# A change to a kernel

A Trainium2 kernel in raw Bass. Each change is traced through the code before it is run; then its result is given, and at the end why.

## The inputs

From the reference program:

~~~python
kernel_name = 'mk_adaln_attn_ffn_d2_seqx_r8_0fa919'
~~~

The reference program's inputs, by name, type and shape:

~~~text
x: float32 [16, 128, 128]
cond_8: float32 [16, 8]
L0_cond_skill_gate: float32 [8, 128, 512]
L0_cond_skill_up: float32 [8, 128, 512]
L0_cond_skill_down: float32 [8, 512, 128]
L0_cond_shared_gate: float32 [128, 512]
L0_cond_shared_up: float32 [128, 512]
L0_cond_shared_down: float32 [512, 128]
L0_attn_key_in: float32 [256, 4, 128]
L0_attn_value_in: float32 [256, 4, 128]
L0_attn_ln_g: float32 [128]
L0_attn_ln_b: float32 [128]
L0_attn_Wu: float32 [256, 128]
L0_attn_bu: float32 [256]
L0_attn_Wv: float32 [256, 128]
L0_attn_bv: float32 [256]
L0_attn_Wb: float32 [128, 128]
L0_attn_bb: float32 [128]
L0_attn_qqw: float32 [128]
L0_attn_qqb: float32 [128]
L0_attn_qkw: float32 [128]
L0_attn_qkb: float32 [128]
L0_attn_lqw: float32 [128]
L0_attn_lqb: float32 [128]
L0_attn_lkw: float32 [128]
L0_attn_lkb: float32 [128]
L0_attn_Wo: float32 [128, 256]
L0_attn_bo: float32 [128]
L0_attn_w_rel: float32 [127]
L0_cond2_W_base: float32 [128, 128]
L0_cond2_b_base: float32 [128]
L0_cond2_As: float32 [8, 16, 128]
L0_cond2_Bs: float32 [8, 128, 16]
L0_ffn_w_gate: float32 [384, 128]
L0_ffn_w_up: float32 [384, 128]
L0_ffn_w_down: float32 [128, 384]
L1_cond_weight: float32 [8, 128, 128]
L1_cond_mask: float32 [128, 128]
L1_cond_bias: float32 [128]
L1_attn_weight_q: float32 [128, 128]
L1_attn_weight_k: float32 [128, 128]
L1_attn_weight_v: float32 [128, 128]
L1_attn_theta: float32 [128]
L1_cond2_W_up: float32 [8, 256, 128]
L1_cond2_b_up: float32 [8, 256]
L1_cond2_W_gate: float32 [8, 256, 128]
L1_cond2_b_gate: float32 [8, 256]
L1_cond2_W_down: float32 [8, 128, 256]
L1_cond2_b_down: float32 [8, 128]
L1_ffn_sim_matrix: float32 [128, 16]
L1_ffn_gates: float32 [16]
L1_ffn_q_proj: float32 [16, 128, 128]
L1_ffn_k_proj: float32 [16, 128, 128]
L1_ffn_v_proj: float32 [16, 128, 128]
L1_ffn_o_proj: float32 [16, 128, 128]
~~~

## The kernel

This version passes the check below. Parts that the changes do not touch are left out, as marked.

~~~python
from contextlib import ExitStack
import numpy as np
import concourse.bass as bass
from concourse import mybir
F32 = mybir.dt.float32
F16 = mybir.dt.float16
BF16 = mybir.dt.bfloat16
I32 = mybir.dt.int32
I16 = mybir.dt.int16
U16 = mybir.dt.uint16
ALU = mybir.AluOpType
ACT = mybir.ActivationFunctionType
X_AX = mybir.AxisListType.X
NB, S, D = 16, 128, 128
# ... lines 15 to 39 left out
LANES = [
# ... lines 41 to 43 left out
    (("mean", 4), ("vvmm", 4), ("turn0", 1), ("turnw0", 1), ("qkvmm", 12)),
    (("varmm", 4), ("ppmm", 4), ("logits", 4), ("turnw", 3), ("scores", 4)),
# ... lines 46 to 48 left out
    (("ret_a", 1), ("fw_hi", 3), ("wbot", 8), ("l16", 4), ("sig_gates", 1), ("sigmoid", 4), ("sig_top", 2), ("gated16", 3), ("z", 4), ("x5", 4), ("qv_out", 8)),
    (("aw_hi", 1), ("xn_hi", 4), ("sig16", 5), ("vv", 4), ("sqr", 4), ("exp", 16)),
    (("route_exp", 2), ("theta", 1), ("q_sh", 4), ("sq", 4), ("rt_exp", 3), ("ptt", 4)),
    (("x_hi", 4), ("wt16", 1), ("wts0", 1), ("wts", 3), ("ot_hi", 3)),
    (("gated", 48), ("weff", 4), ("sin", 32), ("fw_lo", 3), ("k", 4), ("g", 8), ("x1", 4), ("l_max", 4), ("l_lo", 4),
     ("ff_max", 24), ("gate16", 4), ("gated_ff", 5), ("ot_ff", 4), ("o_lo", 12), ("x2", 4), ("pp", 4), ("w2", 2), ("weighed", 64), ("zw", 16)),
    (("xg", 4), ("kadd", 4), ("l_hi", 4), ("gated16_0", 1), ("o_max", 4), ("o_hi", 12), ("x4", 4), ("zlo", 64)),
    (("q", 4), ("sn", 1), ("part_max", 5), ("x3_lo", 4), ("rs", 4)),
    (("cent", 4), ("whole_max", 5), ("z_lo", 4), ("nm", 8)),
    (("const", 2), ("sh_lo", 2), ("sim_sq", 1), ("ffs", 4), ("k_out", 4)),
    (("x_lo", 4), ("xq", 4), ("quant", 12), ("ot_lo", 3)),
    (("route", 30), ("router", 114), ("rw", 3), ("done", 4)),
# ... lines 61 to 74 left out
    def wait_ge(self, name, value):
        of, begin = home(name)
        if self.met.get(of, 0) < begin + value:
            self.met[of] = begin + value
            self.e.wait_ge(self.by_home(of), begin + value)
# ... lines 80 to 82 left out
    def next(self):
        self.n += 1
        return self.sems(self.name)
def program(nc, A, out):
    with ExitStack() as ctx:
# ... lines 88 to 90 left out
        def S(name):
            of, begin = home(name)
            assert begin >= newest.get(of, 0), name
            newest[of] = begin
            raised[name] = raised.get(name, 0) + 1
            return by_home(of)
# ... lines 97 to 100 left out
        BK = [ctx.enter_context(nc.psum_tensor(f"bk{i}", [128, 512], F32)) for i in range(8)]
# ... lines 102 to 121 left out
        FW16 = sb("FW16", [128, 2, 9, 128], F16)
# ... lines 123 to 132 left out
        EIX = sb("EIX", [128, 2, 16], I32)
# ... lines 134 to 183 left out
                ex[6:6] = [("var", g - 1, 0)]
                ex[4:4] = [("mean", g - 1, 0)]
            if g == 3:
                ex[3:3] = [("rs", 1, 0)]
                ex[2:2] = [("rs", 0, 0)]
            order += ex
        NU = len(order)
        SPLITS = {1: (0,), 2: (1, 2), 3: (3,), 4: (4, 5), 5: (6,), 6: (7, 8), 7: (9,), 8: (10, 11), 9: (12,), 10: (13, 14), 11: (15,)}
        real = [k for k in range(NU) if order[k][0] in ("sh", "ex")]
        idx = {k: u for u, k in enumerate(real)}
        UNITS = len(real)
        SHARED, NS = 16, len(slots)
        FULL = 12
        def slot(u):
            n = u - SHARED
            i = n % NS
            return slots[i], f"gx{i}", n // NS + (2 if i < 8 - STAGES else 1 if i < STAGES else 0) + 1
        def spent(u):
            return ("down", u + 1) if u < FULL else ("h_lo", u - FULL + 1)
        def pair(k):
            return BK[2 * (k % 3)], BK[2 * (k % 3) + 1]
        def pair_free(k):
            kind, a, _ = order[k]
            return {"mean": ("cent", a + 1), "var": ("var", a + 1), "rs": ("xg", a + 1)}.get(kind) or ("gated", idx[k] + 1)
# ... lines 208 to 214 stand in the diff
        SNT = sm(21)
        SIG = sm(22)
        BSW = big(4)
        _, U0, U1, BASE, _, QQ = (big(j) for j in range(6))
        XF = X16[:, :, :].rearrange("p a n -> p (a n)").bitcast(F32)
        QK = XF
        VT = WK[:, :, :].rearrange("p a n -> p (a n)").rearrange("p (t f) -> p t f", t=16)
        U = [U0, U1]
        xnv = [XH[:, h, :].rearrange("p (m t) -> p t m", t=16) for h in range(2)]
        qqv = QQ.rearrange("p (m t) -> p t m", t=16)
        qkv = QK.rearrange("p (m t) -> p t m", t=16)
        KT = BASE.rearrange("p (t n) -> p t n", t=16)
        PROJ = {"base": (512, "bb", BASE), "u0": (0, "bu0", U0), "u1": (128, "bu1", U1)}
        LT = XF
        MX = QS
        SLW = RQ[:, 4:5]
        U2 = RQ[:, 5:6]
        U3 = RQ[:, 6:7]
        P16 = RB[:, :].bitcast(F16).rearrange("p (h n) -> p h n", h=2)
        L16 = QT[:, 0:1024].bitcast(I16)
        LH = [WK[:, 0, 1024 * i:1024 * i + 1024].bitcast(F16) for i in range(2)]
        UP = [big(j) for j in range(3)]
        GT = [big(j) for j in range(3, 6)]
        G16 = [WK[:, 0, 0:1024].bitcast(I16), WK[:, 0, 1024:2048].bitcast(I16), WK[:, 1, 0:1024].bitcast(I16)]
        S16 = [WK[:, 1, 1024:2048].bitcast(U16), QT[:, 0:1024].bitcast(U16), QT[:, 1024:2048].bitcast(U16)]
        U16Q = [RC[:, 1024 * j:1024 * j + 1024].bitcast(I16) for j in range(3)]
        OH = [[UP[j][:, 1024 * i:1024 * i + 1024].bitcast(F16) for i in range(2)] for j in range(3)]
        pieces = [(0, slice(0, 1024)), (0, slice(1024, 2048)), (1, slice(0, 2048)), (2, slice(0, 2048))]
        GALL = WK[:, :, :].rearrange("p a n -> p (a n)")[:, 0:3072].bitcast(I16)
        FOLD = [GALL, PK0T[:, 0:1536].bitcast(I16), WEFF[:, 0:768].bitcast(I16), WEFF[:, 768:1152].bitcast(I16), WEFF[:, 1152:1344].bitcast(I16)]
        GTOP, STOP, S16TOP = QS[:, 36:37], QS[:, 37:38], QS[:, 38:39].bitcast(U16)[:, 0:1]
        pieces_s = [(0, slice(0, 1024)), (0, slice(1024, 2048)), (1, slice(0, 2048)), (2, slice(0, 1024)), (2, slice(1024, 2048))]
        def rq(i):
            return RQ[:, i:i + 1]
        C2W = [WEFF[:, CE * i:CE * i + CE] for i in range(2)] + [PK0T[:, CE * i:CE * i + CE] for i in range(2)]
        C2W += [STG[:, i // 2, CE * (i % 2):CE * (i % 2) + CE] for i in range(4)] + [RC[:, CE * i:CE * i + CE] for i in range(8)]
        X3H, Z3H = (big(i).bitcast(F16).rearrange("p (c h n) -> p c h n", c=4, h=2) for i in (0, 1))
        PT, VV = big(2), big(3)
        ATT16 = [AW16[:, 0, 256 + 128 * h:384 + 128 * h] for h in range(2)]
        WV16 = [AW16[:, h, 512:640] for h in range(2)]
        X5 = big(4)
        HALVED = (12, 13, 14, 15, 4, 5, 6, 7)
        GU = {b: (QT if b < 8 else RC)[:, 512 * (b % 4):512 * (b % 4) + 512] for b in HALVED}
        GU16 = {b: C2W[b][:, 0:512].bitcast(F16).rearrange("p (h n) -> p h n", h=2) for b in HALVED}
        X4H = {c: big(5)[:, 512 * c:512 * c + 512].bitcast(F16).rearrange("p (h n) -> p h n", h=2) for c in (1, 3)}
        SU = [WK[:, 0, 256 * i:256 * i + 256] for i in range(3)]
        HG = [WK[:, 1, 256 * i:256 * i + 256] for i in range(3)]
        XSQ = big(0)
# ... lines 263 to 269 stand in the diff
        wd = [nc.dram_tensor(f"expert_weights{c}", (16, 512), F32, kind="Internal") for c in range(4)]
        ID16 = AW16[:, 0, 0:128]
        W2 = AW16[:, 0, 128:256].rearrange("p (t e) -> p t e", e=32)
        WT16 = AW16[0:32, 1, 0:512]
        SEL = FW16[0:32, :, :, :].rearrange("p a k n -> p (a k n)")[:, 0:2048]
        def r16(i):
            o = 768 + 256 * (i % 5)
            return WK[:, i // 5, o:o + 256].rearrange("p (t e) -> p t e", e=16)
        RW = r16(6)
        QP, KP, VS = big(0), big(1), big(2)
        OT16 = big(3).bitcast(F16).rearrange("p (h n) -> p h n", h=2)
        ZB = big(5)
        zf = [ZB[:, 512 * i:512 * i + 512] for i in range(4)]
        ZH = X16[:, :, :].rearrange("p a (r n) -> p r a n", n=512)
        PP = WK[:, 0, :]
        PTT = X5
        NM, SS, RS = (sm(31 + i) for i in range(3))
        NI, LAG = 64, 3
        attention = {16 * c + LAG + 16 + d: (c, i) for c in range(3) for i, d in enumerate((0, 2, 4, 1))}
        attention[60] = (3, 3)
        plan = {}
        for c in range(3):
            for n in range(16):
                plan.setdefault(16 * c + LAG + 21 + n, []).append((c, n // 4, n % 4))
        STEPS = NI + LAG
        groups = [x for k in sorted(plan) for x in plan[k]]
        WO = WEFF[:, :]
        BK_T = (BK[0], BK[1], BK[2], BK[5])
# ... lines 298 to 304 stand in the diff
            return BK[(0, 1)[e1] if e1 < 2 else 6 + e1 % 2]
        def tensor(e):
            q = Eng(e, by_home)
            q.wait_ge("const", 1)
            for _ in range(14):
                e.matmul(BK[7][:, 0:128], ONES[:, :], ONES[:, :], start=True, stop=True)
            q.wait_ge("x_hi", 1)
            for _ in range(4):
                e.matmul(BK[7][:, 0:128], ONES[:, :], ONES[:, :], start=True, stop=True)
            def up(k):
                kind, a, j = order[k]
                u = idx[k]
                if k >= 3:
                    q.wait_ge(*pair_free(k - 3))
                if kind == "sh":
                    q.wait_ge("sh_lo", j // 2 + 1)
                    q.wait_ge("x_lo", a + 1)
                else:
                    w, sem, fills = slot(u)
                    w = w.bitcast(F16)
                    q.wait_ge(sem, 16 * fills)
                    q.wait_ge("x_lo", 4)
                for half, bank in enumerate(pair(k)):
                    if kind == "sh":
                        for n, (wp, xp) in enumerate(PASSES):
                            o = wp * 1536 + 384 * j + 128 * half
                            t = e.matmul(bank[:, :], W16[:, o:o + 128], X16[:, xp, cc(a)], start=(n == 0), stop=(n == 2))
                    else:
                        for jj in range(4):
                            for n, (wp, xp) in enumerate(PASSES):
                                o = 1536 * wp + 512 * half + 128 * jj
                                t = e.matmul(bank[:, bb_(jj)], w[:, o:o + 128], X16[:, xp, bb_(a)], start=(n == 0), stop=(n == 2))
                t.then_inc(S("up"), 1)
            def down(k):
# ... lines 339 to 341 left out
                bank = BK[6 + g % 2]
                if u < FULL:
# ... lines 344 to 347 left out
                    t = e.matmul(bank[:, :], SHW[:, o:o + 128], hf[u % 3], start=(j == 0), stop=(j == 3), skip_group_check=True)
                elif kind == "sh":
# ... lines 350 to 352 left out
                    for n, (wp, xp) in enumerate(PASSES):
                        o = wp * 1536 + 384 * j + 256
                        t = e.matmul(bank[:, :], W16[:, o:o + 128], H16[:, u % 3, xp, :], start=(j == 0 and n == 0), stop=(j == 3 and n == 2), skip_group_check=True)
                else:
# ... lines 357 to 360 left out
                    for jj in range(4):
                        for n, (wp, xp) in enumerate(PASSES):
                            o = 1536 * wp + 1024 + 128 * jj
                            t = e.matmul(bank[:, bb_(a % 4)], w[:, o:o + 128], H16[:, u % 3, xp, bb_(jj)], start=(j == 0 and jj == 0 and n == 0), stop=(j == 1 and jj == 3 and n == 2), skip_group_check=True)
                t.then_inc(S("down"), 1)
            def mean(c, bank):
                q.wait_ge("const", 2)
                q.wait_ge("q", c + 1)
                e.matmul(bank[:, :], ONESK[:, :], QT[:, cc(c)], start=True, stop=True).then_inc(S("mean"), 1)
            def var(c, bank):
                q.wait_ge("sq", c + 1)
                for i in range(4):
                    t = e.matmul(bank[:, i:i + 1], SQ[:, bb_(4 * c + i)], ONESK[:, 0:1], start=True, stop=True)
                if c == 2:
                    q.wait_ge("prep", PREP["sn"])
                    t = e.matmul(bank[:, 16:32], ONES[:, :], sm(20), start=True, stop=True)
                t.then_inc(S("varmm"), 1)
            def rstd(c, bank):
                q.wait_ge("diag", c + 1)
                e.matmul(bank[:, :], ONES[:, :], SQ[:, cc(c)], start=True, stop=True).then_inc(S("rstd"), 1)
# ... lines 381 to 494 left out
            for _ in range(11):
                e.matmul(BK[6][:, :], FW16[:, 0, 0, :], FW16[:, 0, 0:4, :], start=True, stop=True)
            for p in range(24):
# ... lines 498 to 504 left out
                for n, (wp, xp) in enumerate(PASSES):
                    t = e.matmul(BK[p % 7][:, :], FW16[:, wp, 3 * wi + j, :], LH[xp][:, cc(c)], start=(n == 0), stop=(n == 2))
# ... lines 507 to 510 left out
            for _ in range(8):
                e.matmul(BK[6][:, :], FW16[:, 0, 0, :], FW16[:, 0, 0:4, :], start=True, stop=True)
            quant_turn(4)
            for _ in range(6):
                e.matmul(BK[6][:, :], FW16[:, 0, 0, :], FW16[:, 0, 0:4, :], start=True, stop=True)
            for j in range(3):
                for c in range(4):
# ... lines 518 to 521 left out
                    for n, (wp, xp) in enumerate(PASSES):
                        t = e.matmul(BK[c][:, :], FW16[:, wp, 6 + j, :], OH[j][xp][:, cc(c)], start=(j == 0 and n == 0), stop=(j == 2 and n == 2))
# ... lines 524 to 531 left out
            def zmm(c):
                q.wait_ge("x3", c + 1)
                q.wait_ge("mix_lo", 2)
                q.wait_ge(*(("z_lo", c) if c else ("x2", 1)))
# ... lines 536 to 547 left out
            def ppmm(c):
                q.wait_ge("z_lo", c + 1)
                q.wait_ge(*(("pp", c) if c else ("x2", 3)))
# ... lines 551 to 554 left out
            def x4mm(c):
                q.wait_ge("vv", c + 1)
                q.wait_ge("pp", c + 1)
                q.wait_ge(*(("x4", c) if c else ("x2", 4)))
                for i in range(4):
                    t = e.matmul(BK[3][:, bb_(i)], VV[:, bb_(4 * c + i)], PT[:, bb_(4 * c + i)], start=True, stop=True)
                t.then_inc(S("x4mm"), 1)
            def mlp_up(b):
                if b in HALVED:
                    q.wait_ge("c2_lo", HALVED.index(b) + 1)
                    q.wait_ge("x4_lo", b // 8 + 1)
                else:
                    q.wait_ge(f"c2w{b}", 16)
                    q.wait_ge("x4", b // 4 + 1)
                q.wait_ge(*(("hid", 2 * (b - 1)) if b >= 2 else ("x3_lo", 3 + b)))
                for i in range(4):
                    if b in HALVED:
                        for n, (wp, xp) in enumerate(PASSES):
                            t = e.matmul(BK[6 + b % 2][:, bb_(i)], GU16[b][:, wp, bb_(i)], X4H[b // 4][:, xp, bb_(b % 4)], start=(n == 0), stop=(n == 2))
                    else:
                        t = e.matmul(BK[6 + b % 2][:, bb_(i)], C2W[b][:, bb_(i)], XT[:, bb_(b)], start=True, stop=True)
                t.then_inc(S("mlp_up"), 1)
            def mlp_down(b):
                q.wait_ge("hid", 2 * (b + 1))
                q.wait_ge(f"c2w{b}", 32 if b in HALVED else 16)
                if b % 4 == 0:
                    q.wait_ge(*(("x3_lo", 1 + b // 4) if b < 8 else ("x5", b // 4 - 1)))
                for i in range(2):
# ... lines 583 to 592 stand in the diff
                for t_ in range(4 * c, 4 * c + 4):
                    t = e.matmul(bank[:, 256 + t_:257 + t_], XSQ[:, bb_(t_)], ONES[:, 0:1], start=True, stop=True)
# ... lines 595 to 601 stand in the diff
            def spread_weights(e1):
                q.wait_ge("sel", 16)
                q.wait_ge("wt16", 1)
                q.wait_ge(*(("router", ROUTER) if e1 == 0 else ("wt16", 1) if e1 == 1 else ("hid", 32) if e1 < 4 else ("weighed", e1 - 1)))
                e.matmul(bank_w(e1)[:, :], SEL[:, bb_(e1)], WT16, start=True, stop=True).then_inc(S("spread"), 1)
            for job, n in ((x3mm, 0), (x3mm, 1), (x3mm, 2), (zmm, 0), (vvmm, 0), (x3mm, 3), (zmm, 1), (vvmm, 1), (ppmm, 0), (vvmm, 2), (zmm, 2),
                           (ppmm, 1), (x4mm, 0), (vvmm, 3), (zmm, 3), (ppmm, 2), (x4mm, 1), (mlp_up, 0), (ppmm, 3), (mlp_up, 1), (x4mm, 2),
                           (mlp_up, 2), (mlp_down, 0), (mlp_up, 3), (mlp_down, 1), (x4mm, 3)):
                job(n)
# ... lines 611 to 636 stand in the diff
                    for i, (wp, xp) in enumerate(SPLIT):
                        wo = (m * 16 + e1) * 128
                        t = e.matmul(BK[m][:, :], P16[:, wp, wo:wo + 128], ZH[:, n % 4, xp, :], start=(e1 == 0 and i == 0), stop=(e1 == 15 and i == 2))
                    if e1 == 15:
                        t.then_inc(S("qkvmm"), 1)
                if e1 == 0 and c:
                    q.wait_ge("qv_out", 2 * c)
                wo = (32 + e1) * 128
                for b in range(4):
                    for i, (wp, xp) in enumerate(SPLIT):
                        t = e.matmul(BK[2][:, bb_(b)], ZH[:, n % 4, xp, bb_(b)], P16[:, wp, wo:wo + 128], start=(e1 == 0 and b == 0 and i == 0), stop=(e1 == 15 and b == 3 and i == 2), skip_group_check=True)
                if e1 == 15:
                    t.then_inc(S("qkvmm"), 1)
                else:
                    t.then_inc(S("prod_q"), 1)
            def attend(c, i):
                if i == 0:
                    q.wait_ge("qv_out", 2 * c + 1)
                    q.wait_ge("k_out", c + 1)
                    q.wait_ge(*(("ot_lo", c) if c else ("wts", 1)))
                    for b in range(4):
                        t = e.matmul(BK[4][:, bb_(b)], QP[:, bb_(4 * c + b)], KP[:, bb_(4 * c + b)], start=True, stop=True)
                    t.then_inc(S("scores"), 1)
                elif i == 1:
                    q.wait_ge("turned", c + 1)
                    for b in range(4):
                        q.wait_ge("exp", 4 * c + (b + 1 if c == 3 else 4))
                        t = e.transpose(BK[5][:, bb_(b)], PP[:, bb_(4 * c + b)], pk1("ident"))
                    t.then_inc(S("pttmm"), 1)
                elif i == 2:
                    q.wait_ge("ptt", c + 1)
                    q.wait_ge("qv_out", 2 * c + 2)
                    for b in range(4):
                        t = e.matmul(BK[4][:, bb_(b)], VS[:, bb_(4 * c + b)], PTT[:, bb_(4 * c + b)], start=True, stop=True)
                    t.then_inc(S("otmm"), 1)
                else:
                    q.wait_ge(*((("ptt", c), ("wts", 3))[c == 0]))
                    for b in range(4):
                        t = e.transpose(BK[5][:, bb_(b)], XT[:, bb_(4 * c + b)], pk1("ident"))
                    t.then_inc(S("xtmm"), 1)
            def output(n):
                c, b, g = groups[n]
                q.wait_ge("ot_lo", c + 1)
                q.wait_ge(*(("acc", 4 * (n - 2)) if n >= 3 else ("wts", 3)))
                for i, (wp, xp) in enumerate(PASSES):
                    t = e.matmul(bank_o(n)[:, :], OT16[:, xp, bb_(4 * c + b)], P16[:, wp, 6144 + 512 * g:6656 + 512 * g], start=(i == 0), stop=(i == 2))
                t.then_inc(S("prod_o"), 1)
            n = 0
# ... lines 685 to 692 stand in the diff
                    product(k - LAG)
                if k in attention:
                    attend(*attention[k])
                for _ in plan.get(k, ()):
                    output(n)
                    n += 1
            attend(3, 0)
            output(43)
            output(44)
            attend(3, 1)
            output(45)
            attend(3, 2)
            def weighed_output(e1, b):
                q.wait_ge("zw", e1 + 1)
                q.wait_ge("wo", 16)
                if e1 == 0:
                    q.wait_ge(*(("qv_out", 8), ("k_out", 4), ("qv_out", 8), ("ptt", 4))[b])
                return e.matmul(BK_T[b][:, 0:128], ZW[e1][:, bb_(b)], WO[:, bb_(e1)], start=(e1 == 0), stop=(e1 == 15), skip_group_check=True)
            for e1 in range(12):
                for b in range(4):
                    weighed_output(e1, b)
                if e1 in (0, 4):
                    output(46 + (e1 == 4))
            for b in range(4):
# ... lines 717 to 719 left out
        def scalar(e):
# ... lines 721 to 725 left out
            def x_hi(c):
                q.wait_ge(("x0", "x1in", "x2in", "x3in")[c], 16)
                e.activation(X16[:, 0, cc(c)], XT[:, cc(c)], ACT.Copy).then_inc(S("x_hi"), 1)
            def sh_hi(h):
                q.wait_ge(f"sh{h}", 16)
                o = 768 * h
                e.activation(W16[:, o:o + 768], SHW[:, o:o + 768], ACT.Copy, scale=WS).then_inc(S("sh_hi"), 1)
            def expert_hi(i):
                x, o = i // 2, i % 2 * 768
                q.wait_ge(f"gx{x % STAGES}", 16 * (x // STAGES + 1))
                e.activation(RES16[:, x, 0, o:o + 768], slots[x % STAGES][:, o:o + 768], ACT.Copy, scale=WS).then_inc(S("expert_hi"), 1)
# ... lines 737 to 745 left out
            def diag(c):
                q.wait_ge("root", ROOT if c < 2 else 2 * ROOT)
                q.wait_ge("varmm", c + 1)
                for t_ in range(4 * c, 4 * c + 4):
                    t = e.activation(SQ[:, bb_(t_)], pk1("ident"), ACT.Copy, scale=LNS[:, t_:t_ + 1])
# ... lines 751 to 754 left out
            for k in range(NU + 3):
# ... lines 756 to 765 left out
                elif k < NU and order[k][0] == "mean":
# ... lines 767 to 769 left out
                if k - 1 in idx and idx[k - 1] >= FULL:
# ... lines 771 to 774 left out
                    e.activation(H16[:, u % 3, 0, :], hf[u % 3], ACT.Copy).then_inc(S("h_hi"), 1)
# ... lines 776 to 779 left out
                if k == 23:
                    q.wait_ge("pk0", 16)
                    e.activation(AW16[:, 0, :], PK0T[:, 0:640], ACT.Copy, scale=AS).then_inc(S("aw_hi"), 1)
                if k - 3 in idx and order[k - 3][0] == "sh" and order[k - 3][2] == 3:
                    g = order[k - 3][1]
                    q.wait_ge("down", idx[k - 3] + 1)
                    e.activation(QT[:, cc(g)], BK[6 + g % 2][:, :], ACT.Copy, scale=1.0 if g < FULL // 4 else 1.0 / WS).then_inc(S("q_sh"), 1)
# ... lines 787 to 789 left out
            def project(name, c):
                _, b, dst = PROJ[name]
# ... lines 792 to 807 left out
            e.activation(ATT[:, 2, :], BK[0][:, 0:128], ACT.Copy).then_inc(S("ret_a"), 1)
            def c2_hi(b):
                q.wait_ge(f"c2w{b}", 32)
                e.activation(GU[b], GU[b], ACT.Copy, scale=WS).then_inc(S("c2_ws"), 1)
                q.wait_ge("c2_ws", HALVED.index(b) + 1)
                e.activation(GU16[b][:, 0, :], GU[b], ACT.Copy).then_inc(S("c2_hi"), 1)
# ... lines 814 to 817 left out
            for i in range(3):
                q.wait_ge("fwt", i + 1)
                rows = BK[4 + i][:, 0:384].rearrange("p (k n) -> p k n", k=3)
                e.activation(FW16[:, 0, 3 * i:3 * i + 3, :], rows, ACT.Copy, scale=WS).then_inc(S("fw_hi"), 1)
            q.wait_ge("pk2", 16)
            for dst, src, scale in ((ATT16[0], ATT[:, 2, :], AWS), (WV16[0], pk2("Wv1"), WS)):
                q.wait_ge("ret_a", 1)
                e.activation(dst, src, ACT.Copy, scale=scale).then_inc(S("mix_hi"), 1)
            for b in range(12, 16):
                c2_hi(b)
            def wbot(o):
                q.wait_ge("wbotmm", o + 1)
                q.wait_ge("sin", 32)
                e.activation(WBOT[:, :].rearrange("p (b o j) -> p b o j", b=16, o=8)[:, :, o, :],
                             BK[o % 2][:, 0:256].rearrange("p (b j) -> p b j", b=16), ACT.Copy).then_inc(S("wbot"), 1)
# ... lines 833 to 852 left out
            for i, (j, h) in enumerate(pieces):
# ... lines 854 to 860 left out
                for jn, hn in (pieces_s[i:i + 1] if i < 3 else pieces_s[3:]):
                    e.activation(S16[jn][:, hn], GT[jn][:, hn], ACT.Copy, scale=65536.0).then_inc(S("sig16"), 1)
                if i == 3:
                    q.wait_ge("sig_top", 1)
                    e.activation(S16TOP, STOP, ACT.Copy, scale=65536.0).then_inc(S("sig_top"), 1)
# ... lines 866 to 879 left out
            def z(c):
                q.wait_ge("zmm", c + 1)
                e.activation(Z3H[:, c, 0, :], BK[0][:, :], ACT.Copy, scale=WS / AWS).then_inc(S("z"), 1)
            def vv(c):
                q.wait_ge("vvmm", c + 1)
                e.activation(VV[:, cc(c)], BK[1][:, :], ACT.Copy, scale=1.0 / WS).then_inc(S("vv"), 1)
            def su(b):
# ... lines 887 to 889 left out
                if b >= 3:
                    q.wait_ge("hid", 2 * (b - 2))
# ... lines 892 to 894 left out
            def x5(c):
                q.wait_ge("mlp_down", 4 * c + 4)
                for i in range(4):
                    b = 4 * c + i
                    t = e.activation(X5[:, bb_(b)], BK[4 + c % 2][:, bb_(i)], ACT.Identity, bias=BSEL[:, 4, b:b + 1], scale=1.0 / WS if b in HALVED else 1.0)
                t.then_inc(S("x5"), 1)
                q.wait_ge("x5", c + 1)
                q.wait_ge("x4mm", c + 1)
                e.activation(XSQ[:, cc(c)], X5[:, cc(c)], ACT.Square).then_inc(S("sqr"), 1)
            def router_exp(c0, c1):
                q.wait_ge("router", min(c0, 2) * ROUTER + EXP_RT)
                e.activation(RW[:, 4 * c0:4 * c1, :], RW[:, 4 * c0:4 * c1, :], ACT.Tanh, scale=0.5).then_inc(S("rt_exp"), 1)
            def z_hi(k):
                r = k % 4
                q.wait_ge("weighed", k + 1)
                q.wait_ge("p16", 8)
                if k >= 4:
                    c, e1 = (k - 4) // 16, (k - 4) % 16
                    q.wait_ge(*(("prod_q", 15 * c + e1 + 1) if e1 < 15 else ("qkvmm", 3 * c + 3)))
                e.activation(ZH[:, r, 0, :], zf[r], ACT.Copy).then_inc(S("z_hi"), 1)
            def x4_hi(c):
                q.wait_ge("x4", c + 1)
                e.activation(X4H[c][:, 0, :], XT[:, cc(c)], ACT.Copy).then_inc(S("x4_hi"), 1)
            for job, n in ((x3, 0), (x3, 1), (x3, 2), (z, 0), (vv, 0), (x3, 3), (z, 1), (vv, 1), (vv, 2), (z, 2), (vv, 3), (z, 3),
# ... lines 919 to 924 stand in the diff
                    x5((b - 5) // 4)
                if b == 9:
                    router_exp(0, 1)
                if b == 16:
# ... lines 929 to 936 stand in the diff
                q.wait_ge("nm", 2 * c + 2)
                q.wait_ge("router", 3 * ROUTER)
                for b in range(4 * c, 4 * c + 4):
                    e.activation(PP[:, bb_(b)], BK[4][:, bb_(b - 4 * c)], ACT.Exp, bias=NM[:, b:b + 1], scale=ISC,
                                 accum_out=SS[:, b:b + 1]).then_inc(S("exp"), 1)
            def ptt(c):
                q.wait_ge("pttmm", c + 1)
                e.activation(PTT[:, cc(c)], BK[5][:, :], ACT.Copy).then_inc(S("ptt"), 1)
            for k in range(STEPS):
                if k - 1 in attention and attention[k - 1][1] == 3:
                    c = attention[k - 1][0]
                    q.wait_ge("xtmm", c + 1)
# ... lines 949 to 957 stand in the diff
                    e.activation(WTS[c], BK_W[c][0:16, :], ACT.Copy).then_inc(S("wts"), 1)
                if k - 1 in attention:
                    c, i = attention[k - 1]
                    if i == 1:
                        ptt(c)
                    elif i == 2:
                        q.wait_ge("otmm", c + 1)
                        e.activation(OT16[:, 0, cc(c)], BK[4][:, :], ACT.Copy).then_inc(S("ot_hi"), 1)
                if k in attention and attention[k][1] == 0:
                    softmax(attention[k][0])
                if k >= LAG and k < NI + LAG and (k - LAG) % 16 == 15:
                    c = (k - LAG) // 16
                    q.wait_ge("qkvmm", 3 * c + 1)
                    e.activation(QP[:, cc(c)], BK[0][:, :], ACT.Copy).then_inc(S("qv_out"), 1)
                    q.wait_ge("qkvmm", 3 * c + 3)
                    e.activation(VS[:, cc(c)], BK[2][:, :], ACT.Copy).then_inc(S("qv_out"), 1)
            softmax(3)
            ptt(3)
        def vector(e):
            q = Eng(e, by_home)
            route, prep, root = Steps(S, "route"), Steps(S, "prep"), Steps(S, "root")
            tt, ts, stt, red = e.tensor_tensor, e.tensor_scalar, e.scalar_tensor_tensor, e.tensor_reduce
            def then(chain):
# ... lines 981 to 1075 left out
            def prep_fw(part):
# ... lines 1077 to 1083 left out
                elif part == 1:
                    then(prep)
                    tt(fw3, fw3, FR.unsqueeze(2).to_broadcast([128, 36, 32]), ALU.mult).then_inc(prep.next(), 1)
                elif part == 2:
# ... lines 1088 to 1120 left out
            def centred(c, bank):
                q.wait_ge("mean", c + 1)
                q.wait_ge("xq", c + 1)
                tt(QT[:, cc(c)], QT[:, cc(c)], bank[:, :], ALU.subtract).then_inc(S("cent"), 1)
            def variance(c, bank):
                q.wait_ge("varmm", c + 1)
                if c == 2:
                    e.tensor_copy(sm(15), bank[:, 16:32]).then_inc(S("sim_sq"), 1)
                ts(LNV[:, 4 * c:4 * c + 4], bank[:, 0:4], 1e-5, None, ALU.add).then_inc(S("var"), 1)
            def inverse_root(a, b):
# ... lines 1131 to 1136 left out
                for _ in range(3):
# ... lines 1138 to 1150 left out
            def xg(c, bank):
                q.wait_ge("rstd", c + 1)
                q.wait_ge("sq", c + 1)
                stt(QT[:, cc(c)], QT[:, cc(c)], col("ln_g"), bank[:, :], ALU.mult, ALU.mult).then_inc(S("xg"), 1)
# ... lines 1155 to 1159 left out
            for k in range(NU + 3):
                if k < NU:
# ... lines 1162 to 1164 left out
                    elif kind == "var":
# ... lines 1166 to 1169 left out
                    elif kind == "rs":
# ... lines 1171 to 1198 left out
                for _ in range(2):
                    next(ahead, None)
                for _ in range(6):
# ... lines 1202 to 1223 left out
            for _ in inverse_root(8, 32):
# ... lines 1225 to 1235 left out
            def fw_lo(i):
                q.wait_ge("fw_hi", i + 1)
                rows = BK[4 + i][:, 0:384].rearrange("p (k n) -> p k n", k=3)
                stt(FW16[:, 1, 3 * i:3 * i + 3, :], rows, WS, FW16[:, 0, 3 * i:3 * i + 3, :], ALU.mult, ALU.subtract).then_inc(S("fw_lo"), 1)
# ... lines 1240 to 1370 left out
                    q.wait_ge("o_hi", n)
                    tt(OH[j][1][:, cc(c)], G16[j][:, cc(c)], OH[j][0][:, cc(c)], ALU.subtract).then_inc(S("o_lo"), 1)
            for c in range(4):
                q.wait_ge("ffdown", 9 + c)
                q.wait_ge("ffs", 4)
                stt(XT[:, cc(c)], BK[c][:, :], SLW, XT[:, cc(c)], ALU.mult, ALU.add).then_inc(S("x2"), 1)
            def x3_lo(c):
                q.wait_ge("x3", c + 1)
                stt(X3H[:, c, 1, :], BK[4 + c][:, :], col("cbias"), X3H[:, c, 0, :], ALU.add, ALU.subtract).then_inc(S("x3_lo"), 1)
            def z_lo(c):
                q.wait_ge("z", c + 1)
                stt(Z3H[:, c, 1, :], BK[0][:, :], WS / AWS, Z3H[:, c, 0, :], ALU.mult, ALU.subtract).then_inc(S("z_lo"), 1)
            def pp(c):
                q.wait_ge("ppmm", c + 1)
                stt(four(PT[:, cc(c)]), four(BK[2][:, :]), 1.0 / WS, pk1("decT").unsqueeze(1).to_broadcast([128, 4, 128]), ALU.mult, ALU.mult).then_inc(S("pp"), 1)
            def x4(c):
                q.wait_ge("x4mm", c + 1)
                tt(XT[:, cc(c)], XT[:, cc(c)], BK[3][:, :], ALU.add).then_inc(S("x4"), 1)
            def hid(b):
                q.wait_ge("su", b + 1)
                if b >= 3:
                    q.wait_ge("mlp_down", b - 2)
                for i in range(2):
# ... lines 1394 to 1400 stand in the diff
                v = bank[:, 256 + 4 * c0:256 + 4 * c1]
                L, EQ, O1, L2, O2, HD, GA = (r16(i)[:, sl, :] for i in range(7))
                iota = iota16[:, sl, :]
                def b16(ap):
                    return ap.unsqueeze(2).to_broadcast([128, nt, 16])
                yield
                q.wait_ge("logits", c1)
                ts(sq, v, 1e-30, None, ALU.max).then_inc(rt.next(), 1)
                yield
                then(rt)
                ts(nr.bitcast(I32), sq.bitcast(I32), -0.5, 1597463007.0, ALU.mult, ALU.add).then_inc(rt.next(), 1)
                yield
                for _ in range(3):
                    then(rt)
                    tt(rm, nr, nr, ALU.mult).then_inc(rt.next(), 1)
                    yield
                    then(rt)
                    stt(rm, rm, -0.5, sq, ALU.mult, ALU.mult).then_inc(rt.next(), 1)
                    yield
                    then(rt)
                    stt(nr, rm, 1.5, nr, ALU.add, ALU.mult).then_inc(rt.next(), 1)
                    yield
                then(rt)
# ... lines 1424 to 1426 left out
                tt(L, bank[:, 64 * c0:64 * c1].rearrange("p (t e) -> p t e", e=16), b16(nr), ALU.mult).then_inc(rt.next(), 1)
# ... lines 1428 to 1473 left out
                q.wait_ge("rt_exp", c0 + 1)
# ... lines 1475 to 1482 left out
                then(rt)
                tt(GA, GA, HD, ALU.mult).then_inc(rt.next(), 1)
                yield
                then(rt)
                red(su1, GA, X_AX, ALU.add).then_inc(rt.next(), 1)
                yield
                then(rt)
                e.reciprocal(su1, su1).then_inc(rt.next(), 1)
                yield
                then(rt)
                tt(GA, GA, b16(su1), ALU.mult).then_inc(rt.next(), 1)
                assert rt.n == (c0 + 1) * ROUTER
                yield
            def x4_lo(c):
                q.wait_ge("x4_hi", c // 2 + 1)
                tt(X4H[c][:, 1, :], XT[:, cc(c)], X4H[c][:, 0, :], ALU.subtract).then_inc(S("x4_lo"), 1)
            for job, n in ((x3_lo, 0), (x3_lo, 1), (x3_lo, 2), (z_lo, 0), (x3_lo, 3), (z_lo, 1), (pp, 0), (z_lo, 2), (pp, 1), (x4, 0), (z_lo, 3),
                           (pp, 2), (x4, 1), (hid, 0), (x4_lo, 1), (pp, 3), (hid, 1), (x4, 2), (hid, 2), (hid, 3), (x4, 3), (x4_lo, 3)):
                job(n)
            def weights_in_halves():
                then(rt)
                w0 = RW[:, 0:4, :]
                ts(W2[:, :, 0:16], w0, 2048.0, None, ALU.mult).then_inc(S("w2"), 1)
# ... lines 1506 to 1524 stand in the diff
            def gather(n):
                c, b, g = groups[n]
                t_ = 4 * c + b
                q.wait_ge("prod_o", n + 1)
                q.wait_ge("turned", c + 1)
                q.wait_ge("rw", c + 1)
                for i in range(4):
                    e1 = 4 * g + i
                    if g or i:
                        q.wait_ge("acc", 4 * n + i)
                    stt(XT[:, bb_(t_)], bank_o(n)[:, bb_(i)], RW[:, t_, e1:e1 + 1], XT[:, bb_(t_)], ALU.mult, ALU.add).then_inc(S("acc"), 1)
            def negative_max(c):
                sl = slice(4 * c, 4 * c + 4)
                q.wait_ge("scores", c + 1)
                red(NM[:, sl], four(BK[4][:, :]), X_AX, ALU.max).then_inc(S("nm"), 1)
                q.wait_ge("nm", 2 * c + 1)
                ts(NM[:, sl], NM[:, sl], -ISC, None, ALU.mult).then_inc(S("nm"), 1)
            def inverse_sum(c):
                sl = slice(4 * c, 4 * c + 4)
                q.wait_ge("exp", 4 * c + 4)
                e.reciprocal(RS[:, sl], SS[:, sl]).then_inc(S("rs"), 1)
            n = 0
            others = router(2, 4)
            for k in range(STEPS):
                if k < NI:
                    c, e1 = k // 16, k % 16
                    if c == 0 and e1 < SPREADS:
                        q.wait_ge("spread", e1 + 1)
                    else:
                        again = c == 3 or c == 2 and e1 >= SPREADS
                        q.wait_ge(f"wr{8 * (c % 2) + e1 // 2}", 64 if again else 32)
                    q.wait_ge("x5", c + 1)
                    if k >= 4:
# ... lines 1558 to 1572 stand in the diff
                if k - 1 in attention and attention[k - 1][1] == 2:
                    c = attention[k - 1][0]
                    sl = slice(4 * c, 4 * c + 4)
                    q.wait_ge("ot_hi", c + 1)
                    tt(OT16[:, 1, cc(c)], BK[4][:, :], OT16[:, 0, cc(c)], ALU.subtract).then_inc(S("ot_lo"), 1)
                    inverse_sum(c)
                    q.wait_ge("rs", c + 1)
                    tt(RW[:, sl, :], RW[:, sl, :], RS[:, sl].unsqueeze(2).to_broadcast([128, 4, 16]), ALU.mult).then_inc(S("rw"), 1)
                if k >= LAG and k < NI + LAG and (k - LAG) % 16 == 15:
                    c = (k - LAG) // 16
                    q.wait_ge("qkvmm", 3 * c + 2)
                    e.tensor_copy(KP[:, cc(c)], BK[1][:, :]).then_inc(S("k_out"), 1)
                for _ in plan.get(k - 1, ()):
                    gather(n)
                    n += 1
            negative_max(3)
            gather(42)
            gather(43)
            inverse_sum(3)
            for e1 in range(16):
                q.wait_ge("otmm", 4)
                q.wait_ge("zlo", NI)
                q.wait_ge("qkvmm", 12)
                tt(ZW[e1], BK[4][:, :], WR[16 + e1], ALU.mult).then_inc(S("zw"), 1)
# ... lines 1597 to 1650 left out
        def sync(e):
# ... lines 1652 to 1672 left out
            for g in range(4):
                _, v = nc.values_load_multi_w_load_instructions(EIX[0:1, :, 4 * g:4 * g + 4], [mybir.EngineType.SP], min_val=0, max_val=7 * 128, skip_runtime_bounds_check_because="held in range above")
# ... lines 1675 to 1677 left out
            def fetch(u):
                n = u - SHARED
                to, sem, _ = slot(u)
                if n >= NS:
                    q.wait_ge("down", u - NS + 1)
                elif n >= STAGES:
# ... lines 1684 to 1720 left out
            def lay_out(c):
                q.wait_ge(*(("wts", c) if c else ("wts0", 1)))
# ... lines 1723 to 1831 left out
~~~

## The check

Each version is built for the chip and then run in the instruction-level simulator with its race detector on. The run must end, and the outputs must be finite and agree with the reference within bounds. A version can fail by a data race, a semaphore race, a deadlock, NaN or inf, wrong values, a read of memory that it has not written, or a refusal by the build. The simulator fills memory that was never written with NaN and refuses most reads of bytes that still belong to an earlier tile.

## Change 1, to the kernel above

~~~diff
--- before.py
+++ after.py
@@ -208,7 +208,7 @@
         ROOT = 12
         ROUTED, EXP_IN, WEIGHTS, BIASES = 13, 15, 24, 30
         PREP = {"bsc": 1, "kr": 2, "aw": 3, "th": 4, "sn": 5, "on3": 11, "bv": 14, "fq": 21}
-        ROUTER, EXP_RT, LOGITS_RT = 38, 17, 12
+        ROUTER, EXP_RT, LOGITS_RT = 38, 17, 13
         Q_AT, Q_STEPS = (0, 1, 2, 3, 0), (2, 4, 6, 9, 12)
         SMF = SM[:, :, :].rearrange("p a b -> p (a b)")
         LNS, SNS = SM[:, 34, :], SM[:, 35, :]
@@ -263,7 +263,7 @@
         NR, M1, J1, M2, J2, RM, IN, SU1 = (sm(23 + i) for i in range(8))
         iota16 = pk1("iota16").rearrange("p (t e) -> p t e", e=16)
         WTS = [RA[0:16, 6144:6656]] + [RA[0:16, 12288 + 512 * i:12800 + 512 * i] for i in range(3)]
-        BK_W = (BK[3], BK[4], BK[3], BK[5])
+        BK_W = (BK[2], BK[4], BK[3], BK[5])
         WR = [WEFF[:, 512 * i:512 * i + 512] for i in range(4)] + [QT[:, 512 * i:512 * i + 512] for i in range(4)]
         WR += [STG[:, i // 3, 512 * (i % 3):512 * (i % 3) + 512] for i in range(6)] + [PK0T[:, 512 * i:512 * i + 512] for i in range(3)]
         WR += [WBOT[:, 512 * i:512 * i + 512] for i in range(4)] + [RC[:, 512 * i:512 * i + 512] for i in range(12)]
@@ -298,7 +298,7 @@
         ZW = [ZB[:, 512 * i:512 * i + 512] for i in range(4)] + [QT[:, 512 * i:512 * i + 512] for i in range(4)]
         ZW += [STG[:, i // 3, 512 * (i % 3):512 * (i % 3) + 512] for i in range(6)] + [PK0T[:, 512 * i:512 * i + 512] for i in range(2)]
         SPREADS = 4
-        TURN, SEND = {7: (1,), 18: (2, 3)}, {8: (1,), 19: (2, 3)}
+        TURN, SEND = {9: (1,), 18: (2, 3)}, {10: (1,), 19: (2, 3)}
         def bank_o(n):
             return BK[(3, 6, 7)[n % 3]]
         def bank_w(e1):
@@ -583,10 +583,10 @@
                     t = e.matmul(BK[4 + (b // 4) % 2][:, bb_(b % 4)], C2W[b][:, 512 + 128 * i:640 + 128 * i], HG[b % 3][:, bb_(i)], start=(i == 0), stop=(i == 1))
                 t.then_inc(S("mlp_down"), 1)
             def logits(c):
-                bank = BK[(0, 2, 3, 3)[c]]
+                bank = BK[3 if c else 0]
                 q.wait_ge("x5", c + 1)
                 q.wait_ge("sn", 1)
-                q.wait_ge(*(("z_lo", 4), ("pp", 4), ("wts0", 1), ("wts0", 1))[c])
+                q.wait_ge(*(("z_lo", 4), ("x4", 4), ("router", ROUTER + LOGITS_RT), ("router", ROUTER + LOGITS_RT))[c])
                 for t_ in range(4 * c, 4 * c + 4):
                     e.matmul(bank[:, 16 * t_:16 * t_ + 16], X5[:, bb_(t_)], SNT, start=True, stop=True)
                 q.wait_ge("sqr", c + 1)
@@ -595,7 +595,7 @@
                 t.then_inc(S("logits"), 1)
             def turn_weights(c):
                 q.wait_ge("router", (ROUTER, 2 * ROUTER, 3 * ROUTER, 3 * ROUTER)[c])
-                q.wait_ge("x5" if c else "x4", 4)
+                q.wait_ge("x5" if c else "pp", 4)
                 for i in range(4):
                     t = e.transpose(BK_W[c][0:16, bb_(i)], RW[:, 4 * c + i, :], pk1("ident"))
                 t.then_inc(S("turnw" if c else "turnw0"), 1)
@@ -611,26 +611,29 @@
             for b in range(4, 18):
                 if b < 16:
                     mlp_up(b)
+                if b == 7:
+                    logits(0)
+                if b == 13:
+                    spread_weights(0)
+                    spread_weights(1)
                 mlp_down(b - 2)
-                if b in (7, 11, 16):
-                    logits(b // 4 - 1 if b < 16 else 2)
-                if b == 13:
+                if b == 12:
                     q.wait_ge("w2", 2)
                     q.wait_ge("vv", 4)
                     for i in range(4):
                         t = e.matmul(BK[1][0:32, bb_(i)], W2[:, i, :], ID16, start=True, stop=True)
                     t.then_inc(S("turn0"), 1)
+                if b == 13:
                     turn_weights(0)
-                if b == 15:
-                    spread_weights(0)
-                    spread_weights(1)
+                if b == 14:
+                    logits(1)
             def product(n):
                 c, e1 = n // 16, n % 16
                 q.wait_ge("zlo", n + 1)
                 q.wait_ge("p16", 8)
                 if n == 0:
                     q.wait_ge("weighed", 2)
-                    q.wait_ge("router", ROUTER + LOGITS_RT)
+                    q.wait_ge("wts0", 1)
                 for m in range(2):
                     if e1 == 0 and c:
                         q.wait_ge(*(("k_out", c) if m else ("qv_out", 2 * c - 1)))
@@ -685,8 +688,12 @@
             for k in range(STEPS):
                 if 2 <= k + 1 < SPREADS:
                     spread_weights(k + 1)
-                if k == 4:
-                    logits(3)
+                if k == 2:
+                    q.wait_ge("x5", 3)
+                    for _ in range(6):
+                        e.matmul(BK[4][:, :], FW16[:, 0, 0, :], FW16[:, 0, 0:4, :], start=True, stop=True)
+                if k in (5, 7):
+                    logits(2 if k == 5 else 3)
                 for c in TURN.get(k, ()):
                     turn_weights(c)
                 if LAG <= k < NI + LAG:
@@ -919,6 +926,9 @@
                            (su, 0), (x4_hi, 1), (su, 1), (su, 2), (su, 3), (x4_hi, 3), (su, 4)):
                 job(n)
             for b in range(5, 20):
+                if b == 13:
+                    q.wait_ge("turn0", 1)
+                    e.activation(WT16, BK[1][0:32, :], ACT.Copy).then_inc(S("wt16"), 1)
                 if b < 16:
                     su(b)
                 if b in (5, 9, 13, 17):
@@ -929,8 +939,6 @@
                     z_hi(0)
                     z_hi(1)
                 if b == 14:
-                    q.wait_ge("turn0", 1)
-                    e.activation(WT16, BK[1][0:32, :], ACT.Copy).then_inc(S("wt16"), 1)
                     q.wait_ge("turnw0", 1)
                     e.activation(WTS[0], BK_W[0][0:16, :], ACT.Copy).then_inc(S("wts0"), 1)
             def softmax(c):
@@ -949,9 +957,9 @@
                     e.activation(XT[:, cc(c)], BK[5][:, :], ACT.Copy).then_inc(S("turned"), 1)
                 if 2 <= k < NI:
                     z_hi(k)
-                if k == 2:
+                if k == 6:
                     router_exp(1, 2)
-                if k == 11:
+                if k == 14:
                     router_exp(2, 4)
                 for c in SEND.get(k, ()):
                     q.wait_ge("turnw", c)
@@ -1394,7 +1402,7 @@
                     stt(HG[b % 3][:, bb_(i)], BK[6 + b % 2][:, bb_(2 + i)], (BSELW[:, i, b:b + 1] if b in HALVED else BSEL[:, 2 + i, b:b + 1]), SU[b % 3][:, bb_(i)], ALU.add, ALU.mult).then_inc(S("hid"), 1)
             rt = Steps(S, "router")
             def router(c0, c1):
-                bank = BK[(0, 2, 3)[c0]]
+                bank = BK[3 if c0 else 0]
                 sl = slice(4 * c0, 4 * c1)
                 nt = 4 * (c1 - c0)
                 nr, m1, j1, m2, j2, rm, inn, su1, sq = (x[:, sl] for x in (NR, M1, J1, M2, J2, RM, IN, SU1, sm(35)))
@@ -1506,19 +1514,16 @@
                 q.wait_ge("w2", 1)
                 stt(W2[:, :, 16:32], w0, 2048.0, W2[:, :, 0:16], ALU.mult, ALU.subtract).then_inc(S("w2"), 1)
             first = router(0, 1)
-            for b in range(4, 15):
+            for b in range(4, 14):
                 hid(b)
-                if b >= 6:
+                if 5 <= b < 10:
                     for _ in range(7):
                         next(first, None)
-                if b == 12:
+                if b == 10:
                     for _ in first:
                         pass
                     weights_in_halves()
-                    second = router(1, 2)
-                if b > 12:
-                    for _ in range(8):
-                        next(second, None)
+            second = router(1, 2)
             def lower(n):
                 q.wait_ge("z_hi", n + 1)
                 tt(ZH[:, n % 4, 1, :], zf[n % 4], ZH[:, n % 4, 0, :], ALU.subtract).then_inc(S("zlo"), 1)
@@ -1558,15 +1563,15 @@
                         q.wait_ge("z_hi", k - 3)
                         q.wait_ge("zlo", k - 3)
                     tt(zf[k % 4], X5[:, cc(c)], bank_w(e1)[:, :] if c == 0 and e1 < SPREADS else WR[16 * (c % 2) + e1], ALU.mult).then_inc(S("weighed"), 1)
-                if k == 0:
-                    hid(15)
                 if 0 < k <= NI:
                     lower(k - 1)
-                if k < 6:
-                    for _ in range(4):
+                if k < 2:
+                    hid(14 + k)
+                elif k < 9:
+                    for _ in range(3 if k == 2 else 6):
                         next(second, None)
                 else:
-                    for _ in range(3 if k < 17 else 9):
+                    for _ in range(4 if k < 17 else 9):
                         next(others, None)
                 if k in attention and attention[k][1] == 0:
                     negative_max(attention[k][0])
~~~

### Trace

1. The hunks in order:
 - `LOGITS_RT` 12 to 13.
 - `BK_W[0]` BK3 to BK2.
 - `TURN`/`SEND` for c=1: 7/8 to 9/10.
 - `logits`: banks become 0,3,3,3, with new guards.
 - `turn_weights(0)` guard: `x4` to `pp`.
 - PE tail: logits(0) at b=7, `turn0` at b=12, spreads at b=13 before `mlp_down(11)`, logits(1) at b=14, logits(2) moved into the k loop.
 - `product(0)` guard becomes `wts0`.
 - Six filler matmuls into BK4 at k=2; logits(2) and logits(3) at k=5 and 7.
 - Scalar: `wt16` at the head of b=13; `router_exp` at k=6 and 14.
 - Vector: router bank, interleaving of `first`/`second`/`others`, hid(14) at k=0 and hid(15) at k=1.

2. Lane order, since `S` asserts `begin >= newest`. PE lane `varmm, ppmm, logits, turnw, scores`: the fourth logits is at k=7, turnw at 9 and 18, scores first at 16*0+3+16=19. PE lane `vvmm, turn0, turnw0, qkvmm`: b=12, b=13, k=18. Scalar lane `x_hi, wt16, wts0, wts, ot_hi`: 13, 14, k=10 and 19, then 24. Lane `sq, rt_exp, ptt`: b=9, k=6, k=14, then 22. `hid` is now raised after `zlo` has begun, but the printed lane holding `zlo` has no `hid`. `hid` already followed `weighed` and interleaved with `router` before the change. All ascend.

3. BK0. logits(0) waits `z_lo` 4, so the last z read is over. `spread_weights(0)` waits `router` 38, past all of router(0). `product(0)` waits `weighed` 2. Closed.

4. BK1. `turn0` waits `vv` 4; spread(1) follows `wt16` 1, the scalar read of BK1. `product(0)` is covered by `weighed` 2. WT16 is written after `turn0`, and both spreads wait `wt16`.

5. BK2. `turn_weights(0)` now writes `BK_W[0]` there. `q.wait_ge("x5" if c else "pp", 4)` covers the last `pp` read of BK2. The scalar copy to `WTS[0]` raises `wts0`, and `product(0)` waits `wts0` 1 before writing BK2. Logits no longer touch BK2, so the removed router guard has nothing to protect there.

6. BK3. logits(1) waits `x4` 4, the last read of x4mm. logits(2) writes columns 128..191 and 264..267 of the bank router(1) reads at 64..127 and 260..263; the Trainium skill's PSUM page calls PE write against Vector read in one bank and quadrant a collision even at disjoint columns. Is 13 the right step? Step 1 reads `v`, step 2 seeds, nine more make 11. Lines 1424 to 1426 sit after a `then(rt)` and can hold one step, so the read into `L` is 12 or 13. The wait on 38+13=51 covers either. No later bank read is printed; 1428 to 1473 are left out. logits(3) has the same guard. router(2,4) reads only after `logits` 4. turn_weights(2) waits `router` 114, and outputs wait `wts` 3.

7. BK4 filler at k=2. Last occupant is mlp_down(8..11), read by x5(2), which raises `x5` 3, exactly the wait. The operand `FW16[:, 0, 0:4, :]` was filled by `fw_hi`; its first 32 partitions now hold SEL, whose `sel` 16 this queue already awaited. The result is never read; turn_weights(1) follows on the same queue with `start` set by the transpose. No hazard appears.

8. BK6/BK7. spread(2) and spread(3) wait `hid` 32, thus hid(15), now at Vector k=1. Vector needs `spread` 3 only at k=2. At k=1 Vector does weighed(1), lower(0), hid(15). lower(0) needs z_hi(0), which needs `weighed` 1; z_hi(1) needs `weighed` 2, issued before. mlp_down(15) at PE b=17 needs `hid` 32, and none of Vector k=0 and k=1 needs it. `weighed` 1 needs `spread` 1 from PE b=13. mlp_up(15) needs `hid` 28, done by hid(13). No cycle.

9. Tail of the first router. At Vector b=5 the second `next` waits `logits` 1. PE reaches logits(0) after mlp_up(7), needing `hid` 12, exactly hid(0..5), which precede. x5(0) needs mlp_down(3), `hid` 8. rt_exp at scalar b=9 needs mlp_up(9) (`hid` 16) and x5(1), mlp_down(7) (`hid` 16). Vector passes step 17 at b=7 after hid(7), which gives 16. Safe wherever the `rt_exp` wait stands after 17.

10. PE b=12 needs `w2` 2, raised after hid(10); mlp_up(12) needs `hid` 22, also hid(10). Scalar b=13 waits turn0, which PE has issued; PE spread(0) then waits wt16. mlp_up(13) needs hid(11), issued by Vector independently. No knot.

11. Count of `second`: one leading yield plus 38 steps is 39 calls. New calls: 3 at k=2, 6 at k=3..8, total 39. Exactly enough for the assert and `router` 76, provided each hidden step has one yield as the printed ones do. Previously 16+24=40. `others`: 4*8=32 by k=16, 41 at k=17, before turn_weights(2) at PE k=18.

12. Where does the hidden chain meet `rt_exp`? The old schedule had made 24 calls by the end of k=1, with exp on scalar k=2 behind `weighed` 3, so a wait within those calls would have hung it; the wait lies at call 25 or later. New calls end at 21 at k=5 and 27 at k=6. Scalar k=6 needs `weighed` 7, issued at the start of Vector k=6, and `prod_q` 3. For `others`, call 25 is at k=15; scalar k=14 needs `router` 93, call 18, at k=13. Safe.

13. PE at k=5 stops in logits(2) for `router` 51, call 14, at Vector k=4. Vector k=4 needs lower(3), so z_hi(3), which needs only `weighed` 4. lower(4) at k=5 needs `prod_q` 1 from PE k=3. logits(3) at k=7 needs x5(3), whose mlp_down(15) is long issued. PE k=9 needs `router` 76, Vector k=8, whose lower(7) needs `prod_q` 4, PE k=6. Closed.

14. SBUF reuse: zf[1] and zf[3] alias X4H[1] and X4H[3]. zf[3] is written at k=3, after hid(15) has awaited mlp_up(15)'s result through `su`; zf[1] at k=1 follows mlp_up(7) long since. The DMA waits for the WR slots are left out and untouched.

15. Forecast: a pass. The riskiest new access is logits(2) writing BK3 beside router(1)'s reads; `("router", ROUTER + LOGITS_RT)` with 13 closes it. What remains is the exact 39-call count, resting on hidden steps.

Verdict before the run: it passes the check (chance of passing: 85 in 100).

### Result

The version passed the check. It also gave the right result on a Trainium2 chip.

## Why change 1 passed

A near version failed with a data race:

~~~text
PsumBankConflict: PSUM bank conflict (core 0): PE WRITE(bk3) and the earlier DVE READ(bk3) both use PSUM bank 3, partitions 0-31, and nothing orders them: the earlier instruction is DVE instruction #503 and engine PE is only synchronized with DVE instructions through #502.
Prior Instruction I-2758 : DVE TensorTensor wait:S[route]>=80 out=[dt.float32@WK_set+832:[[4096, 128], [1, 64]]] in=[dt.float32@bk3_set+64:[[512, 128], [1, 64]], dt.float32@SM_set+372:[[640, 128], [1, 4], [0, 16]]] op=AluOpType.mult  update:S[route]++1
[cut]
~~~

From that version to this one:

~~~diff
--- before.py
+++ after.py
@@ -209,5 +209,5 @@
         ROUTED, EXP_IN, WEIGHTS, BIASES = 13, 15, 24, 30
         PREP = {"bsc": 1, "kr": 2, "aw": 3, "th": 4, "sn": 5, "on3": 11, "bv": 14, "fq": 21}
-        ROUTER, EXP_RT, LOGITS_RT = 38, 17, 12
+        ROUTER, EXP_RT, LOGITS_RT = 38, 17, 13
         Q_AT, Q_STEPS = (0, 1, 2, 3, 0), (2, 4, 6, 9, 12)
         SMF = SM[:, :, :].rearrange("p a b -> p (a b)")
~~~

The version holds where `logits(2)` reuses BK3. `logits(2)` makes PE write columns 128..191 and 264..267 of that bank. `router(1, 2)` still has Vector reads there: `v` at 260..263, and `bank[:, 64 * c0:64 * c1]` at 64..127 for `L`. The columns are disjoint, but the PSUM page and the message both treat a bank and quadrant as one place for two engines.

The read into `L` is router(1)'s last printed bank read, and `LOGITS_RT = 38, 17, 13` makes `("router", ROUTER + LOGITS_RT)` equal 51.

The near run fixes the count. Its DVE TensorTensor reads `bk3_set+64` with 64 columns, waits `S[route]>=80` and then adds one. The lane `("route", 30), ("router", 114)` puts router at base 30, so the read waits for router 50 and raises 51, which is step 13 of router(1) after the first 38. With `LOGITS_RT` at 12, PE waited only for 50. The message says the same: PE was synchronised through #502 and the read was #503. The message cuts off the PE instruction. By its write to bk3 it is likely the first matmul of `logits(2)`.

The trace in hindsight. The forecast was right. Step 6 decided it, by finding the bank shared at disjoint columns and testing the wait of 51 against the last printed read. It left the read's step at "12 or 13"; the message settles it as 13. Step 6 rested on lines 1424 to 1426 and 1428 to 1473, step 9 on an `rt_exp` wait whose place in the count is unseen, and step 11 on one yield per hidden step. Step 12 inferred the place of that wait from the old schedule, and steps 2 and 14 left unseen lanes and DMA waits open. The pass settles for the simulator that the 39 calls satisfy the assert, that the lanes ascend and that no deadlock arises. The chip run gave the right result as well.

To carry over. When a change lets PE write a PSUM bank that Vector is still reading for an earlier group, even at other columns, count the increments up to and including the last Vector read of that bank. Then check that the PE wait reaches the value this read itself raises.
